# A change to a kernel

A Trainium2 kernel in Tile for eight cores. Each change is traced through the code before it is run; then its result is given, and at the end why.

## The reference

~~~python
import numpy as np
import jax
import jax.numpy as jnp
def _softmax(x, axis=-1):
    return jax.nn.softmax(x, axis=axis)
def _gelu(x):
    return jax.nn.gelu(x, approximate=True)
def _silu(x):
    return jax.nn.silu(x)
def _sigmoid(x):
    return jax.nn.sigmoid(x)
def _layernorm(x, axis=-1, eps=1e-05):
    m = jnp.mean(x, axis=axis, keepdims=True)
    v = jnp.var(x, axis=axis, keepdims=True)
    return (x - m) / jnp.sqrt(v + eps)
def _scatter_add(tgt, idx, src, axis=0):
    return tgt.at[idx].add(src)
def _segment_sum(src, seg, n):
    return jax.ops.segment_sum(src, seg, n)
kernel_name = 'mk_seq_preln_d1_jaxref_r8_9956cf'
def setup_float32(seed: int=0):
    np.random.seed(seed)
    _w = jnp.asarray
    def _L0_attn_setup():
        import jax, jax.numpy as jnp
        import numpy as np
        NUM_HEADS = 16
        EPS = 1e-06
        def _split_heads(t, h):
            b, s, d = t.shape
            return t.reshape(b, s, h, d // h).transpose(0, 2, 1, 3)
        key = jax.random.key(0)
        ks = jax.random.split(key, 6)
        b, s, d = (4, 512, 128)
        scale = 1.0 / np.sqrt(d)
        return {'x': jax.random.normal(ks[0], (b, s, d), dtype=jnp.float32), 'wq': jax.random.normal(ks[1], (d, d), dtype=jnp.float32) * scale, 'wk': jax.random.normal(ks[2], (d, d), dtype=jnp.float32) * scale, 'wv': jax.random.normal(ks[3], (d, d), dtype=jnp.float32) * scale, 'wo': jax.random.normal(ks[4], (d, d), dtype=jnp.float32) * scale, 'bo': jnp.zeros((d,), dtype=jnp.float32)}
    _L0_attn_in = _L0_attn_setup()
    def _L0_ffn_setup():
        import jax, jax.numpy as jnp
        import numpy as np
        D_MODEL = 128
        N_EXPERTS = 16
        TOP_K = 2
        EXPERT_DIM = 128
        SHARED_DIM = 256
        B, T = (2, 128)
        key = jax.random.key(0)
        ks = jax.random.split(key, 7)
        std = 0.02
        return {'x': jax.random.normal(ks[0], (B, T, D_MODEL), dtype=jnp.float32), 'router_w': jax.random.normal(ks[1], (N_EXPERTS, D_MODEL), dtype=jnp.float32) * std, 'gate_up_w': jax.random.normal(ks[2], (N_EXPERTS, D_MODEL, 2 * EXPERT_DIM), dtype=jnp.float32) * std, 'down_w': jax.random.normal(ks[3], (N_EXPERTS, EXPERT_DIM, D_MODEL), dtype=jnp.float32) * std, 'shared_gate_w': jax.random.normal(ks[4], (SHARED_DIM, D_MODEL), dtype=jnp.float32) * std, 'shared_up_w': jax.random.normal(ks[5], (SHARED_DIM, D_MODEL), dtype=jnp.float32) * std, 'shared_down_w': jax.random.normal(ks[6], (D_MODEL, SHARED_DIM), dtype=jnp.float32) * std}
    _L0_ffn_in = _L0_ffn_setup()
    _d = {'L0_attn_x': _L0_attn_in['x'], 'L0_attn_wq': _L0_attn_in['wq'], 'L0_attn_wk': _L0_attn_in['wk'], 'L0_attn_wv': _L0_attn_in['wv'], 'L0_attn_wo': _L0_attn_in['wo'], 'L0_attn_bo': _L0_attn_in['bo'], 'L0_ffn_router_w': _L0_ffn_in['router_w'], 'L0_ffn_gate_up_w': _L0_ffn_in['gate_up_w'], 'L0_ffn_down_w': _L0_ffn_in['down_w'], 'L0_ffn_shared_gate_w': _L0_ffn_in['shared_gate_w'], 'L0_ffn_shared_up_w': _L0_ffn_in['shared_up_w'], 'L0_ffn_shared_down_w': _L0_ffn_in['shared_down_w']}
    _x0 = _d['L0_attn_x']
    _d['L0_attn_x'] = jax.random.normal(jax.random.fold_in(jax.random.key(0), 1), (16, 256, 128), dtype=_x0.dtype)
    del _x0
    return _d
def reference_float32(L0_attn_x, L0_attn_wq, L0_attn_wk, L0_attn_wv, L0_attn_wo, L0_attn_bo, L0_ffn_router_w, L0_ffn_gate_up_w, L0_ffn_down_w, L0_ffn_shared_gate_w, L0_ffn_shared_up_w, L0_ffn_shared_down_w):
    def _L0_attn_ref(x, wq, wk, wv, wo, bo):
        import jax, jax.numpy as jnp
        import numpy as np
        NUM_HEADS = 16
        EPS = 1e-06
        def _split_heads(t, h):
            b, s, d = t.shape
            return t.reshape(b, s, h, d // h).transpose(0, 2, 1, 3)
        h = NUM_HEADS
        q = _split_heads(x @ wq.T, h)
        k = _split_heads(x @ wk.T, h)
        v = _split_heads(x @ wv.T, h)
        qf = jax.nn.elu(q) + 1.0
        kf = jax.nn.elu(k) + 1.0
        k_sum = jnp.sum(kf, axis=-2)
        denom = jnp.sum(qf * k_sum[:, :, None, :], axis=-1, keepdims=True) + EPS
        kv = jnp.einsum('bhsd,bhse->bhde', kf, v)
        q_kv = jnp.einsum('bhsd,bhde->bhse', qf, kv)
        out = q_kv / denom
        b, _, s, dh = out.shape
        out = out.transpose(0, 2, 1, 3).reshape(b, s, h * dh)
        return out @ wo.T + bo
    def _L0_ffn_ref(x, router_w, gate_up_w, down_w, shared_gate_w, shared_up_w, shared_down_w):
        import jax, jax.numpy as jnp
        import numpy as np
        D_MODEL = 128
        N_EXPERTS = 16
        TOP_K = 2
        EXPERT_DIM = 128
        SHARED_DIM = 256
        B, T = (2, 128)
        Bb, Tt, C = x.shape
        N = Bb * Tt
        E = gate_up_w.shape[0]
        logits = jnp.einsum('btc,ec->bte', x, router_w)
        top_vals, top_idx = jax.lax.top_k(logits, TOP_K)
        gates = jax.nn.sigmoid(top_vals)
        xf = x.reshape(N, C)
        sel = top_idx.reshape(N, TOP_K)
        gw = gates.reshape(N, TOP_K)
        w_full = jnp.zeros((N, E), dtype=x.dtype).at[jnp.arange(N)[:, None], sel].add(gw)
        gu = jnp.einsum('nc,ech->neh', xf, gate_up_w)
        gate, up = jnp.split(gu, 2, axis=-1)
        h = jax.nn.silu(gate) * up
        out_all = jnp.einsum('neh,ehc->nec', h, down_w)
        moe = jnp.einsum('ne,nec->nc', w_full, out_all).reshape(Bb, Tt, C)
        sg = jnp.einsum('btc,sc->bts', x, shared_gate_w)
        su = jnp.einsum('btc,sc->bts', x, shared_up_w)
        shared = jnp.einsum('bts,cs->btc', jax.nn.silu(sg) * su, shared_down_w)
        return moe + shared
    x = L0_attn_x
    x = x + _L0_attn_ref(_layernorm(x, axis=-1), L0_attn_wq, L0_attn_wk, L0_attn_wv, L0_attn_wo, L0_attn_bo)
    x = x + _L0_ffn_ref(_layernorm(x, axis=-1), L0_ffn_router_w, L0_ffn_gate_up_w, L0_ffn_down_w, L0_ffn_shared_gate_w, L0_ffn_shared_up_w, L0_ffn_shared_down_w)
    return x
_drawn_inputs = setup_float32
def setup_float32(seed=0):
    import zlib
    import numpy as np
    out = dict(_drawn_inputs(seed))
    spreads = {'L0_attn_bo': (0.0, 0.1)}
    factors = {'L0_attn_wq': 3.425,
     'L0_ffn_router_w': 8.0,
     'L0_ffn_gate_up_w': 8.0,
     'L0_ffn_down_w': 8.0,
     'L0_ffn_shared_gate_w': 6.899,
     'L0_ffn_shared_up_w': 6.837,
     'L0_ffn_shared_down_w': 6.81}
    for name, (base, spread) in spreads.items():
        noise = np.random.default_rng([zlib.crc32(name.encode()), seed]).standard_normal(out[name].shape)
        drawn = base * np.exp(spread * noise) if base else spread * noise
        out[name] = jnp.asarray(drawn.astype(out[name].dtype))
    for name, factor in factors.items():
        out[name] = (out[name] * factor).astype(out[name].dtype)
    return out
def setup_inputs():
    return {k: jnp.asarray(v).astype(jnp.bfloat16) for k, v in setup_float32(0).items()}
def reference(**inputs):
    out = reference_float32(**{k: v.astype(jnp.float32) for k, v in inputs.items()})
    return jax.tree.map(lambda v: v.astype(jnp.bfloat16), out)
~~~

## The kernel

This version passes the check below.

~~~python
from concourse import bass, mybir
from concourse.masks import make_identity
BF = mybir.dt.bfloat16
F32 = mybir.dt.float32
AF = mybir.ActivationFunctionType
OP = mybir.AluOpType
E = 16
EPS_LN = 1e-5
EPS_ATTN = 1e-6
def input_shard_spec():
    return {"L0_attn_x": (("core_a", "core_b", "hbm"), None, None)}
def kernel(tc, ins, outs):
    nc = tc.nc
    x = ins["L0_attn_x"]
    out = outs[0]
    V, S, T, G = nc.vector, nc.scalar, nc.tensor, nc.gpsimd
    with (
        tc.sbuf_pool(name="const", bufs=1) as cp,
        tc.sbuf_pool(name="work", bufs=2) as wp,
        tc.sbuf_pool(name="ffn", bufs=3) as fp,
        tc.psum_pool(name="ps", bufs=6) as pp,
        tc.psum_pool(name="acc", bufs=1) as ap_,
        tc.tile_pool(name="dram", bufs=1, space=bass.MemoryType.DRAM) as dp,
    ):
        S.preload_act_table_set("natural_log_exp_and_others")
        xs = [cp.tile([128, 2, 128], BF, name=f"x{b}") for b in range(2)]
        nc.sync.dma_start(out=xs[0][:], in_=x[0].rearrange("(p j) c -> p j c", p=128))
        wa = cp.tile([128, 4, 128], BF, name="wa")
        S.dma_start(out=wa[:, 0, :], in_=ins["L0_attn_wq"][:, :])
        nc.sync.dma_start(out=wa[:, 1, :], in_=ins["L0_attn_wk"][:, :])
        S.dma_start(out=wa[:, 2, :], in_=ins["L0_attn_wv"][:, :])
        nc.sync.dma_start(out=xs[1][:], in_=x[1].rearrange("(p j) c -> p j c", p=128))
        S.dma_start(out=wa[:, 3, :], in_=ins["L0_attn_wo"][:, :])
        bo2 = cp.tile([1, 2, 128], BF, name="bo2")
        rw = cp.tile([E, 128], BF, name="rw")
        nc.sync.dma_start(out=rw[:], in_=ins["L0_ffn_router_w"][:, :])
        for j in range(2):
            nc.sync.dma_start(out=bo2[:, j, :], in_=ins["L0_attn_bo"][:].rearrange("(o c) -> o c", o=1))
        sg = cp.tile([128, 2, 128], BF, name="sg")
        su = cp.tile([128, 2, 128], BF, name="su")
        sd = cp.tile([128, 256], BF, name="sd")
        nc.sync.dma_start(out=sg[:], in_=ins["L0_ffn_shared_gate_w"].rearrange("(t p) c -> p t c", p=128))
        nc.sync.dma_start(out=su[:], in_=ins["L0_ffn_shared_up_w"].rearrange("(t p) c -> p t c", p=128))
        nc.sync.dma_start(out=sd[:], in_=ins["L0_ffn_shared_down_w"][:, :])
        gu = []
        dn = []
        for q in range(4):
            g_ = cp.tile([128, 4, 256], BF, name=f"gu{q}")
            d_ = cp.tile([128, 4, 128], BF, name=f"dn{q}")
            nc.sync.dma_start(out=g_[:], in_=ins["L0_ffn_gate_up_w"][4 * q : 4 * q + 4].rearrange("e c h -> c e h"))
            nc.sync.dma_start(out=d_[:], in_=ins["L0_ffn_down_w"][4 * q : 4 * q + 4].rearrange("e h c -> h e c"))
            gu.append(g_)
            dn.append(d_)
        idb = cp.tile([128, 128], BF, name="idb")
        idf = cp.tile([128, 128], F32, name="idf")
        make_identity(nc, idf[:])
        V.tensor_copy(idb[:], idf[:])
        mask = cp.tile([128, 2, 16, 8], BF, name="mask")
        V.memset(mask[:], 1.0)
        G.affine_select(out=mask[:], in_=mask[:], pattern=[[0, 2], [-8, 16], [0, 8]], base=0,
                        channel_multiplier=1, compare_op=OP.is_ge, fill=0.0)
        G.affine_select(out=mask[:], in_=mask[:], pattern=[[0, 2], [8, 16], [0, 8]], base=7,
                        channel_multiplier=-1, compare_op=OP.is_ge, fill=0.0)
        ones = cp.tile([1, 256], BF, name="ones")
        V.memset(ones[:], 1.0)
        epsb = cp.tile([128, 1], F32, name="epsb")
        V.memset(epsb[:], EPS_LN)
        epsa = cp.tile([128, 1], F32, name="epsa")
        V.memset(epsa[:], EPS_ATTN)
        neg1 = cp.tile([128, 1], F32, name="neg1")
        V.memset(neg1[:], -1.0)
        vext = []
        for b in range(2):
            v_ = cp.tile([128, 2, 256], BF, name=f"vext{b}")
            V.memset(v_[:, :, 128:256], 1.0)
            vext.append(v_)
        def ps(name):
            return pp.tile([128, 512], F32, name=name, tag="ps")
        def psb(name):
            return pp.tile([128, 1024], BF, name=name, tag="ps")
        wt_ps = psb("wt_ps")
        for i in range(4):
            T.transpose(wt_ps[:, 128 * i : 128 * i + 128], wa[:, i, :], idb[:])
        wt = cp.tile([128, 512], BF, name="wt")
        S.copy(wt[:], wt_ps[:, 0:512])
        sw_ps = psb("sw_ps")
        for i in range(2):
            T.transpose(sw_ps[:, 128 * i : 128 * i + 128], sg[:, i, :], idb[:])
            T.transpose(sw_ps[:, 256 + 128 * i : 384 + 128 * i], su[:, i, :], idb[:])
            T.transpose(sw_ps[:, 512 + 128 * i : 640 + 128 * i], sd[:, 128 * i : 128 * i + 128], idb[:])
        T.transpose(sw_ps[:, 768:784], rw[:], idb[0:E, 0:E])
        sw = cp.tile([128, 768], BF, name="sw")
        V.tensor_copy(sw[:], sw_ps[:, 0:768])
        rwt = cp.tile([128, E], F32, name="rwt")
        V.tensor_copy(rwt[:], sw_ps[:, 768:784])
        acc = [ap_.tile([128, 2, 128], F32, name=f"acc{b}") for b in range(2)]
        wdram = [dp.tile([E, 256], BF, name=f"wdram{b}") for b in range(2)]
        xn2T = [cp.tile([128, 256], BF, name=f"xn2T{b}") for b in range(2)]
        wb = [cp.tile([128, E, 256], BF, name=f"wb{b}") for b in range(2)]
        def layernorm(src, dst, pre):
            st = wp.tile([128, 2, 6], F32, name=pre + "st")
            mv = wp.tile([128, 2, 2], F32, name=pre + "mv")
            for j in range(2):
                V.bn_stats(st[:, j, :], src[:, j, :])
            for j in range(2):
                V.bn_aggr(mv[:, j, :], st[:, j, :])
            r = wp.tile([128, 2], F32, name=pre + "r")
            S.activation(r[:], mv[:, :, 1], AF.Ln, bias=epsb[:])
            S.activation(r[:], r[:], AF.Exp, scale=-0.5)
            for j in range(2):
                V.tensor_scalar(dst[:, j, :], src[:, j, :], mv[:, j, 0:1], r[:, j : j + 1], OP.subtract, OP.mult)
        def attention(b):
            xb = xs[b]
            xn = wp.tile([128, 2, 128], BF, name="xn")
            layernorm(xb, xn, "l1")
            tp = psb("tp")
            for j in range(2):
                T.transpose(tp[:, 128 * j : 128 * j + 128], xn[:, j, :], idb[:])
            xnT = wp.tile([128, 256], BF, name="xnT")
            S.copy(xnT[:], tp[:, 0:256])
            qp = ps("qp")
            T.matmul(qp[:, 0:256], ones[:, 0:128], ones[:], start=True, stop=False)
            T.matmul(qp[:, 0:256], wt[:, 0:128], xnT[:], start=False, stop=True)
            kv = ps("kv")
            for j in range(2):
                T.matmul(kv[:, 256 * j : 256 * j + 256], xnT[:, 128 * j : 128 * j + 128], wt[:, 128:384], start=True, stop=True)
            kv3 = kv[:].rearrange("p (j f) -> p j f", j=2)
            ek = wp.tile([128, 2, 128], BF, name="ek")
            eq = wp.tile([128, 256], BF, name="eq")
            k1 = wp.tile([128, 2, 128], BF, name="k1")
            S.activation(ek[:], kv3[:, :, 0:128], AF.Exp)
            V.tensor_scalar(ek[:], ek[:], 1.0, None, OP.min)
            kf = wp.tile([128, 2, 128], BF, name="kf")
            V.scalar_tensor_tensor(kf[:], kv3[:, :, 0:128], 1.0, ek[:], OP.add, OP.max)
            S.copy(vext[b][:, :, 0:128], kv3[:, :, 128:256])
            S.activation(eq[:], qp[:, 0:256], AF.Exp, bias=neg1[:])
            qf = wp.tile([128, 256], BF, name="qf")
            V.scalar_tensor_tensor(qf[:], eq[:], 1.0, qp[:, 0:256], OP.min, OP.max)
            kvs = ps("kvs")
            for j in range(2):
                T.matmul(kvs[:, 0:256], kf[:, j, :], vext[b][:, j, :], start=(j == 0), stop=(j == 1))
            bd = wp.tile([128, 256], BF, name="bd")
            V.tensor_tensor(bd[:], kvs[:, 0:256], mask[:].rearrange("p a h d -> p (a h d)"), OP.mult)
            den = ps("den")
            T.matmul(den[:, 0:256], bd[:, 128:256], qf[:], start=True, stop=True)
            num = ps("num")
            T.matmul(num[:, 0:256], bd[:, 0:128], qf[:], start=True, stop=True)
            ld = wp.tile([128, 256], F32, name="ld")
            S.activation(ld[:], den[:, 0:256], AF.Ln, bias=epsa[:])
            S.activation(ld[:], ld[:], AF.Exp, scale=-1.0)
            at = wp.tile([128, 256], BF, name="at")
            V.tensor_tensor(at[:], num[:, 0:256], ld[:], OP.mult)
            a = acc[b]
            T.matmul(a[:].rearrange("p j c -> p (j c)"), idb[:], xb[:].rearrange("p j c -> p (j c)"), start=True, stop=False, skip_group_check=True)
            T.matmul(a[:].rearrange("p j c -> p (j c)"), ones[:, 0:128], bo2[:].rearrange("p j c -> p (j c)"), start=False, stop=False, skip_group_check=True)
            for j in range(2):
                T.matmul(a[:, j, :], at[:, 128 * j : 128 * j + 128], wt[:, 384:512], start=False, stop=(j == 1), skip_group_check=True)
            xn2 = wp.tile([128, 2, 128], F32, name="xn2")
            layernorm(a, xn2, "l2")
            tp2 = ps("tp2")
            for j in range(2):
                T.transpose(tp2[:, 128 * j : 128 * j + 128], xn2[:, j, :], idf[:])
            xf = wp.tile([128, 256], F32, name="xf")
            V.tensor_copy(xf[:], tp2[:, 0:256])
            S.copy(xn2T[b][:], tp2[:, 0:256])
            lg = ps("lg")
            for j in range(2):
                T.matmul(lg[:, E * j : E * j + E], xf[:, 128 * j : 128 * j + 128], rwt[:], start=True, stop=True)
            sgm = wp.tile([128, 2 * E], F32, name="sgm")
            S.activation(sgm[:], lg[:, 0 : 2 * E], AF.Exp, scale=-1.0)
            m8 = wp.tile([128, 2, 8], F32, name="m8")
            for j in range(2):
                V.max(m8[:, j, :], lg[:, E * j : E * j + E])
            V.tensor_scalar(sgm[:], sgm[:], 1.0, None, OP.add)
            V.reciprocal(sgm[:], sgm[:])
            w = wp.tile([128, 2, E], BF, name="w")
            for j in range(2):
                V.scalar_tensor_tensor(w[:, j, :], lg[:, E * j : E * j + E], m8[:, j, 1:2], sgm[:, E * j : E * j + E], OP.is_ge, OP.mult)
            wtp = psb("wtp")
            for j in range(2):
                T.transpose(wtp[0:E, 128 * j : 128 * j + 128], w[:, j, :], idb[:])
            wT = wp.tile([E, 256], BF, name="wT")
            V.tensor_copy(wT[:], wtp[0:E, 0:256])
            nc.sync.dma_start(out=wdram[b][:], in_=wT[:])
            src = wdram[b][:].rearrange("(o e) t -> o e t", o=1)
            for h in range(4):
                nc.sync.dma_start(out=wb[b][:, 4 * h : 4 * h + 4, :], in_=src[:, 4 * h : 4 * h + 4, :].to_broadcast([128, 4, 256]))
        def ffn_pair(b, gw, uw, dw, urhs):
            g = ps("g")
            u = ps("u")
            for i in range(2):
                T.matmul(g[:, 256 * i : 256 * i + 256], gw[i], xn2T[b][:], start=True, stop=True)
            for i in range(2):
                T.matmul(u[:, 256 * i : 256 * i + 256], uw[i], urhs[i], start=True, stop=True)
            s = fp.tile([128, 512], BF, name="s")
            S.activation(s[:], g[:], AF.Silu)
            h = fp.tile([128, 512], BF, name="h")
            V.tensor_tensor(h[:], u[:], s[:], OP.mult)
            for i in range(2):
                for j in range(2):
                    T.matmul(acc[b][:, j, :], h[:, 256 * i + 128 * j : 256 * i + 128 * j + 128], dw[i], start=False, stop=True, skip_group_check=True)
        def ffn(b):
            ffn_pair(b, [sw[:, 128 * i : 128 * i + 128] for i in range(2)],
                     [sw[:, 256 + 128 * i : 384 + 128 * i] for i in range(2)],
                     [sw[:, 512 + 128 * i : 640 + 128 * i] for i in range(2)],
                     [xn2T[b][:]] * 2)
            for pr in range(8):
                q, e0 = pr // 2, 2 * (pr % 2)
                xw = fp.tile([128, 2, 256], BF, name="xw", bufs=4)
                eng = V if pr % 2 else G
                eng.tensor_tensor(xw[:], xn2T[b][:].rearrange("p (o t) -> p o t", o=1).to_broadcast([128, 2, 256]),
                                  wb[b][:, 2 * pr : 2 * pr + 2, :], OP.mult)
                ffn_pair(b, [gu[q][:, e0 + i, 0:128] for i in range(2)],
                         [gu[q][:, e0 + i, 128:256] for i in range(2)],
                         [dn[q][:, e0 + i, :] for i in range(2)],
                         [xw[:, i, :] for i in range(2)])
        res = [cp.tile([128, 256], BF, name=f"res{b}") for b in range(2)]
        every = [cp.tile([128, 8, 256], BF, name=f"every{b}") for b in range(2)]
        attention(0)
        attention(1)
        with tc.collective(replica_groups=[list(range(8))], shared_outs=[every[0][:], every[1][:]], sems=2) as cc:
            for b in range(2):
                ffn(b)
                S.copy(res[b][:], acc[b][:].rearrange("p j c -> p (j c)"))
                inc = cc.remote_dma_broadcast_einops(every[b][:], res[b][:], remote_sem=cc.sems[b], repeat="R p f -> S p R f")
                cc.wait_inc(cc.sems[b], inc, acquire=[every[b][:]])
                nc.sync.dma_start(
                    out=out.rearrange("(r b) (p j) c -> b p r (j c)", b=2, j=2)[b],
                    in_=every[b][:],
                )
~~~

## The check

Each version is built for the chip and then run in the instruction-level simulator with its race detector on. The run must end, and the outputs must be finite and agree with the reference within bounds. A version can fail by a data race, a semaphore race, a deadlock, NaN or inf, wrong values, a read of memory that it has not written, or a refusal by the build. The simulator fills memory that was never written with NaN and refuses most reads of bytes that still belong to an earlier tile. Tile gives a tile its slot at its first write; tiles of one tag take their slots in the order in which the code first writes them, while other ready work may be reordered; a deadlock over slots is found when the kernel is built.

## Change 1, to the kernel above

~~~diff
--- before.py
+++ after.py
@@ -1,12 +1,14 @@
 from concourse import bass, mybir
-from concourse.masks import make_identity
 BF = mybir.dt.bfloat16
+FH = mybir.dt.float16
 F32 = mybir.dt.float32
 AF = mybir.ActivationFunctionType
 OP = mybir.AluOpType
+ET = mybir.EngineType
 E = 16
 EPS_LN = 1e-5
 EPS_ATTN = 1e-6
+SC = 1.0 / 256.0
 def input_shard_spec():
     return {"L0_attn_x": (("core_a", "core_b", "hbm"), None, None)}
 def kernel(tc, ins, outs):
@@ -17,210 +19,278 @@
     with (
         tc.sbuf_pool(name="const", bufs=1) as cp,
         tc.sbuf_pool(name="work", bufs=2) as wp,
-        tc.sbuf_pool(name="ffn", bufs=3) as fp,
+        tc.sbuf_pool(name="ffn", bufs=4) as fp,
         tc.psum_pool(name="ps", bufs=6) as pp,
         tc.psum_pool(name="acc", bufs=1) as ap_,
         tc.tile_pool(name="dram", bufs=1, space=bass.MemoryType.DRAM) as dp,
     ):
-        S.preload_act_table_set("natural_log_exp_and_others")
-        xs = [cp.tile([128, 2, 128], BF, name=f"x{b}") for b in range(2)]
-        nc.sync.dma_start(out=xs[0][:], in_=x[0].rearrange("(p j) c -> p j c", p=128))
-        wa = cp.tile([128, 4, 128], BF, name="wa")
-        S.dma_start(out=wa[:, 0, :], in_=ins["L0_attn_wq"][:, :])
-        nc.sync.dma_start(out=wa[:, 1, :], in_=ins["L0_attn_wk"][:, :])
-        S.dma_start(out=wa[:, 2, :], in_=ins["L0_attn_wv"][:, :])
-        nc.sync.dma_start(out=xs[1][:], in_=x[1].rearrange("(p j) c -> p j c", p=128))
-        S.dma_start(out=wa[:, 3, :], in_=ins["L0_attn_wo"][:, :])
-        bo2 = cp.tile([1, 2, 128], BF, name="bo2")
-        rw = cp.tile([E, 128], BF, name="rw")
-        nc.sync.dma_start(out=rw[:], in_=ins["L0_ffn_router_w"][:, :])
-        for j in range(2):
-            nc.sync.dma_start(out=bo2[:, j, :], in_=ins["L0_attn_bo"][:].rearrange("(o c) -> o c", o=1))
-        sg = cp.tile([128, 2, 128], BF, name="sg")
-        su = cp.tile([128, 2, 128], BF, name="su")
-        sd = cp.tile([128, 256], BF, name="sd")
-        nc.sync.dma_start(out=sg[:], in_=ins["L0_ffn_shared_gate_w"].rearrange("(t p) c -> p t c", p=128))
-        nc.sync.dma_start(out=su[:], in_=ins["L0_ffn_shared_up_w"].rearrange("(t p) c -> p t c", p=128))
-        nc.sync.dma_start(out=sd[:], in_=ins["L0_ffn_shared_down_w"][:, :])
-        gu = []
-        dn = []
-        for q in range(4):
-            g_ = cp.tile([128, 4, 256], BF, name=f"gu{q}")
-            d_ = cp.tile([128, 4, 128], BF, name=f"dn{q}")
-            nc.sync.dma_start(out=g_[:], in_=ins["L0_ffn_gate_up_w"][4 * q : 4 * q + 4].rearrange("e c h -> c e h"))
-            nc.sync.dma_start(out=d_[:], in_=ins["L0_ffn_down_w"][4 * q : 4 * q + 4].rearrange("e h c -> h e c"))
-            gu.append(g_)
-            dn.append(d_)
-        idb = cp.tile([128, 128], BF, name="idb")
-        idf = cp.tile([128, 128], F32, name="idf")
-        make_identity(nc, idf[:])
-        V.tensor_copy(idb[:], idf[:])
-        mask = cp.tile([128, 2, 16, 8], BF, name="mask")
-        V.memset(mask[:], 1.0)
-        G.affine_select(out=mask[:], in_=mask[:], pattern=[[0, 2], [-8, 16], [0, 8]], base=0,
-                        channel_multiplier=1, compare_op=OP.is_ge, fill=0.0)
-        G.affine_select(out=mask[:], in_=mask[:], pattern=[[0, 2], [8, 16], [0, 8]], base=7,
-                        channel_multiplier=-1, compare_op=OP.is_ge, fill=0.0)
-        ones = cp.tile([1, 256], BF, name="ones")
-        V.memset(ones[:], 1.0)
-        epsb = cp.tile([128, 1], F32, name="epsb")
-        V.memset(epsb[:], EPS_LN)
-        epsa = cp.tile([128, 1], F32, name="epsa")
-        V.memset(epsa[:], EPS_ATTN)
-        neg1 = cp.tile([128, 1], F32, name="neg1")
-        V.memset(neg1[:], -1.0)
-        vext = []
-        for b in range(2):
-            v_ = cp.tile([128, 2, 256], BF, name=f"vext{b}")
-            V.memset(v_[:, :, 128:256], 1.0)
-            vext.append(v_)
-        def ps(name):
-            return pp.tile([128, 512], F32, name=name, tag="ps")
-        def psb(name):
-            return pp.tile([128, 1024], BF, name=name, tag="ps")
-        wt_ps = psb("wt_ps")
-        for i in range(4):
-            T.transpose(wt_ps[:, 128 * i : 128 * i + 128], wa[:, i, :], idb[:])
-        wt = cp.tile([128, 512], BF, name="wt")
-        S.copy(wt[:], wt_ps[:, 0:512])
-        sw_ps = psb("sw_ps")
-        for i in range(2):
-            T.transpose(sw_ps[:, 128 * i : 128 * i + 128], sg[:, i, :], idb[:])
-            T.transpose(sw_ps[:, 256 + 128 * i : 384 + 128 * i], su[:, i, :], idb[:])
-            T.transpose(sw_ps[:, 512 + 128 * i : 640 + 128 * i], sd[:, 128 * i : 128 * i + 128], idb[:])
-        T.transpose(sw_ps[:, 768:784], rw[:], idb[0:E, 0:E])
-        sw = cp.tile([128, 768], BF, name="sw")
-        V.tensor_copy(sw[:], sw_ps[:, 0:768])
-        rwt = cp.tile([128, E], F32, name="rwt")
-        V.tensor_copy(rwt[:], sw_ps[:, 768:784])
-        acc = [ap_.tile([128, 2, 128], F32, name=f"acc{b}") for b in range(2)]
-        wdram = [dp.tile([E, 256], BF, name=f"wdram{b}") for b in range(2)]
-        xn2T = [cp.tile([128, 256], BF, name=f"xn2T{b}") for b in range(2)]
-        wb = [cp.tile([128, E, 256], BF, name=f"wb{b}") for b in range(2)]
-        def layernorm(src, dst, pre):
-            st = wp.tile([128, 2, 6], F32, name=pre + "st")
-            mv = wp.tile([128, 2, 2], F32, name=pre + "mv")
-            for j in range(2):
-                V.bn_stats(st[:, j, :], src[:, j, :])
-            for j in range(2):
-                V.bn_aggr(mv[:, j, :], st[:, j, :])
-            r = wp.tile([128, 2], F32, name=pre + "r")
-            S.activation(r[:], mv[:, :, 1], AF.Ln, bias=epsb[:])
-            S.activation(r[:], r[:], AF.Exp, scale=-0.5)
-            for j in range(2):
-                V.tensor_scalar(dst[:, j, :], src[:, j, :], mv[:, j, 0:1], r[:, j : j + 1], OP.subtract, OP.mult)
-        def attention(b):
-            xb = xs[b]
-            xn = wp.tile([128, 2, 128], BF, name="xn")
-            layernorm(xb, xn, "l1")
-            tp = psb("tp")
-            for j in range(2):
-                T.transpose(tp[:, 128 * j : 128 * j + 128], xn[:, j, :], idb[:])
-            xnT = wp.tile([128, 256], BF, name="xnT")
-            S.copy(xnT[:], tp[:, 0:256])
-            qp = ps("qp")
-            T.matmul(qp[:, 0:256], ones[:, 0:128], ones[:], start=True, stop=False)
-            T.matmul(qp[:, 0:256], wt[:, 0:128], xnT[:], start=False, stop=True)
-            kv = ps("kv")
-            for j in range(2):
-                T.matmul(kv[:, 256 * j : 256 * j + 256], xnT[:, 128 * j : 128 * j + 128], wt[:, 128:384], start=True, stop=True)
-            kv3 = kv[:].rearrange("p (j f) -> p j f", j=2)
-            ek = wp.tile([128, 2, 128], BF, name="ek")
-            eq = wp.tile([128, 256], BF, name="eq")
-            k1 = wp.tile([128, 2, 128], BF, name="k1")
-            S.activation(ek[:], kv3[:, :, 0:128], AF.Exp)
-            V.tensor_scalar(ek[:], ek[:], 1.0, None, OP.min)
-            kf = wp.tile([128, 2, 128], BF, name="kf")
-            V.scalar_tensor_tensor(kf[:], kv3[:, :, 0:128], 1.0, ek[:], OP.add, OP.max)
-            S.copy(vext[b][:, :, 0:128], kv3[:, :, 128:256])
-            S.activation(eq[:], qp[:, 0:256], AF.Exp, bias=neg1[:])
-            qf = wp.tile([128, 256], BF, name="qf")
-            V.scalar_tensor_tensor(qf[:], eq[:], 1.0, qp[:, 0:256], OP.min, OP.max)
-            kvs = ps("kvs")
-            for j in range(2):
-                T.matmul(kvs[:, 0:256], kf[:, j, :], vext[b][:, j, :], start=(j == 0), stop=(j == 1))
-            bd = wp.tile([128, 256], BF, name="bd")
-            V.tensor_tensor(bd[:], kvs[:, 0:256], mask[:].rearrange("p a h d -> p (a h d)"), OP.mult)
-            den = ps("den")
-            T.matmul(den[:, 0:256], bd[:, 128:256], qf[:], start=True, stop=True)
-            num = ps("num")
-            T.matmul(num[:, 0:256], bd[:, 0:128], qf[:], start=True, stop=True)
-            ld = wp.tile([128, 256], F32, name="ld")
-            S.activation(ld[:], den[:, 0:256], AF.Ln, bias=epsa[:])
-            S.activation(ld[:], ld[:], AF.Exp, scale=-1.0)
-            at = wp.tile([128, 256], BF, name="at")
-            V.tensor_tensor(at[:], num[:, 0:256], ld[:], OP.mult)
-            a = acc[b]
-            T.matmul(a[:].rearrange("p j c -> p (j c)"), idb[:], xb[:].rearrange("p j c -> p (j c)"), start=True, stop=False, skip_group_check=True)
-            T.matmul(a[:].rearrange("p j c -> p (j c)"), ones[:, 0:128], bo2[:].rearrange("p j c -> p (j c)"), start=False, stop=False, skip_group_check=True)
-            for j in range(2):
-                T.matmul(a[:, j, :], at[:, 128 * j : 128 * j + 128], wt[:, 384:512], start=False, stop=(j == 1), skip_group_check=True)
-            xn2 = wp.tile([128, 2, 128], F32, name="xn2")
-            layernorm(a, xn2, "l2")
-            tp2 = ps("tp2")
-            for j in range(2):
-                T.transpose(tp2[:, 128 * j : 128 * j + 128], xn2[:, j, :], idf[:])
-            xf = wp.tile([128, 256], F32, name="xf")
-            V.tensor_copy(xf[:], tp2[:, 0:256])
-            S.copy(xn2T[b][:], tp2[:, 0:256])
-            lg = ps("lg")
-            for j in range(2):
-                T.matmul(lg[:, E * j : E * j + E], xf[:, 128 * j : 128 * j + 128], rwt[:], start=True, stop=True)
-            sgm = wp.tile([128, 2 * E], F32, name="sgm")
-            S.activation(sgm[:], lg[:, 0 : 2 * E], AF.Exp, scale=-1.0)
-            m8 = wp.tile([128, 2, 8], F32, name="m8")
-            for j in range(2):
-                V.max(m8[:, j, :], lg[:, E * j : E * j + E])
-            V.tensor_scalar(sgm[:], sgm[:], 1.0, None, OP.add)
-            V.reciprocal(sgm[:], sgm[:])
-            w = wp.tile([128, 2, E], BF, name="w")
-            for j in range(2):
-                V.scalar_tensor_tensor(w[:, j, :], lg[:, E * j : E * j + E], m8[:, j, 1:2], sgm[:, E * j : E * j + E], OP.is_ge, OP.mult)
-            wtp = psb("wtp")
-            for j in range(2):
-                T.transpose(wtp[0:E, 128 * j : 128 * j + 128], w[:, j, :], idb[:])
-            wT = wp.tile([E, 256], BF, name="wT")
-            V.tensor_copy(wT[:], wtp[0:E, 0:256])
-            nc.sync.dma_start(out=wdram[b][:], in_=wT[:])
-            src = wdram[b][:].rearrange("(o e) t -> o e t", o=1)
-            for h in range(4):
-                nc.sync.dma_start(out=wb[b][:, 4 * h : 4 * h + 4, :], in_=src[:, 4 * h : 4 * h + 4, :].to_broadcast([128, 4, 256]))
-        def ffn_pair(b, gw, uw, dw, urhs):
-            g = ps("g")
-            u = ps("u")
-            for i in range(2):
-                T.matmul(g[:, 256 * i : 256 * i + 256], gw[i], xn2T[b][:], start=True, stop=True)
-            for i in range(2):
-                T.matmul(u[:, 256 * i : 256 * i + 256], uw[i], urhs[i], start=True, stop=True)
-            s = fp.tile([128, 512], BF, name="s")
-            S.activation(s[:], g[:], AF.Silu)
-            h = fp.tile([128, 512], BF, name="h")
-            V.tensor_tensor(h[:], u[:], s[:], OP.mult)
-            for i in range(2):
-                for j in range(2):
-                    T.matmul(acc[b][:, j, :], h[:, 256 * i + 128 * j : 256 * i + 128 * j + 128], dw[i], start=False, stop=True, skip_group_check=True)
-        def ffn(b):
-            ffn_pair(b, [sw[:, 128 * i : 128 * i + 128] for i in range(2)],
-                     [sw[:, 256 + 128 * i : 384 + 128 * i] for i in range(2)],
-                     [sw[:, 512 + 128 * i : 640 + 128 * i] for i in range(2)],
-                     [xn2T[b][:]] * 2)
-            for pr in range(8):
-                q, e0 = pr // 2, 2 * (pr % 2)
-                xw = fp.tile([128, 2, 256], BF, name="xw", bufs=4)
-                eng = V if pr % 2 else G
-                eng.tensor_tensor(xw[:], xn2T[b][:].rearrange("p (o t) -> p o t", o=1).to_broadcast([128, 2, 256]),
-                                  wb[b][:, 2 * pr : 2 * pr + 2, :], OP.mult)
-                ffn_pair(b, [gu[q][:, e0 + i, 0:128] for i in range(2)],
-                         [gu[q][:, e0 + i, 128:256] for i in range(2)],
-                         [dn[q][:, e0 + i, :] for i in range(2)],
-                         [xw[:, i, :] for i in range(2)])
         res = [cp.tile([128, 256], BF, name=f"res{b}") for b in range(2)]
         every = [cp.tile([128, 8, 256], BF, name=f"every{b}") for b in range(2)]
-        attention(0)
-        attention(1)
-        with tc.collective(replica_groups=[list(range(8))], shared_outs=[every[0][:], every[1][:]], sems=2) as cc:
+        with (
+            tc.collective(replica_groups=[list(range(8))], shared_outs=[every[0][:], every[1][:]], sems=2) as cc,
+            tc.manual_schedule(engines={ET.PE, ET.Activation, ET.DVE, ET.Pool, ET.SP}),
+        ):
+            def ps(name):
+                return pp.tile([128, 512], F32, name=name, tag="ps")
+            def psh(name):
+                return pp.tile([128, 1024], FH, name=name, tag="ps")
+            xs = [cp.tile([128, 2, 128], BF, name=f"x{b}") for b in range(2)]
+            wa = cp.tile([128, 4, 128], BF, name="wa")
+            bo1 = cp.tile([1, 128], BF, name="bo1")
+            rw = cp.tile([E, 128], BF, name="rw")
+            sg = cp.tile([128, 2, 128], BF, name="sg")
+            su = cp.tile([128, 2, 128], BF, name="su")
+            sd = cp.tile([128, 256], BF, name="sd")
+            gu = [cp.tile([128, 4, 256], BF, name=f"gu{q}") for q in range(4)]
+            dn = [cp.tile([128, 4, 128], BF, name=f"dn{q}") for q in range(4)]
             for b in range(2):
-                ffn(b)
+                nc.sync.dma_start(out=xs[b][:], in_=x[b].rearrange("(p j) c -> p j c", p=128))
+            S.dma_start(out=wa[:, 1, :], in_=ins["L0_attn_wk"][:, :])
+            S.dma_start(out=wa[:, 2, :], in_=ins["L0_attn_wv"][:, :])
+            S.dma_start(out=wa[:, 0, :], in_=ins["L0_attn_wq"][:, :])
+            S.preload_act_table_set("natural_log_exp_and_others")
+            nc.sync.dma_start(out=wa[:, 3, :], in_=ins["L0_attn_wo"][:, :])
+            nc.sync.dma_start(out=bo1[:], in_=ins["L0_attn_bo"][:].rearrange("(o c) -> o c", o=1))
+            nc.sync.dma_start(out=rw[:], in_=ins["L0_ffn_router_w"][:, :])
+            nc.sync.dma_start(out=sg[:], in_=ins["L0_ffn_shared_gate_w"].rearrange("(t p) c -> p t c", p=128))
+            nc.sync.dma_start(out=su[:], in_=ins["L0_ffn_shared_up_w"].rearrange("(t p) c -> p t c", p=128))
+            nc.sync.dma_start(out=sd[:], in_=ins["L0_ffn_shared_down_w"][:, :])
+            for q in range(4):
+                nc.sync.dma_start(out=gu[q][:], in_=ins["L0_ffn_gate_up_w"][4 * q : 4 * q + 4].rearrange("e c h -> c e h"))
+                nc.sync.dma_start(out=dn[q][:], in_=ins["L0_ffn_down_w"][4 * q : 4 * q + 4].rearrange("e h c -> h e c"))
+            idh = cp.tile([128, 128], FH, name="idh")
+            G.memset(idh[:], 1.0)
+            G.affine_select(out=idh[:], in_=idh[:], pattern=[[-1, 128]], base=0, channel_multiplier=1,
+                            compare_op=OP.is_equal, fill=0.0)
+            zz = cp.tile([128, 512], FH, name="zz")
+            V.memset(zz[:], 0.0)
+            mask = cp.tile([128, 2, 16, 8], FH, name="mask")
+            G.memset(mask[:], SC)
+            G.affine_select(out=mask[:], in_=mask[:], pattern=[[0, 2], [-8, 16], [0, 8]], base=0,
+                            channel_multiplier=1, compare_op=OP.is_ge, fill=0.0)
+            G.affine_select(out=mask[:], in_=mask[:], pattern=[[0, 2], [8, 16], [0, 8]], base=7,
+                            channel_multiplier=-1, compare_op=OP.is_ge, fill=0.0)
+            ones = cp.tile([1, 256], BF, name="ones")
+            V.memset(ones[:], 1.0)
+            kone = cp.tile([1, 2, 128], BF, name="kone")
+            V.memset(kone[:, 0, :], 1.0)
+            V.memset(kone[:, 1, :], 0.0)
+            epsb = cp.tile([128, 1], F32, name="epsb")
+            V.memset(epsb[:], EPS_LN)
+            epsa = cp.tile([128, 1], F32, name="epsa")
+            V.memset(epsa[:], EPS_ATTN * SC)
+            mhalf = cp.tile([128, 2], F32, name="mhalf")
+            V.memset(mhalf[:], -0.5)
+            neg1 = cp.tile([128, 1], F32, name="neg1")
+            V.memset(neg1[:], -1.0)
+            vext = []
+            for b in range(2):
+                v_ = cp.tile([128, 2, 256], FH, name=f"vext{b}")
+                V.memset(v_[:, :, 128:256], 1.0)
+                vext.append(v_)
+            def warm(n, cols=512):
+                d = ps("dummy")
+                for _ in range(n):
+                    T.matmul(d[:, 0:cols], zz[:, 0:128], zz[:, 0:cols], start=True, stop=True)
+            warm(4)
+            acc = [ap_.tile([128, 2, 128], F32, name=f"acc{b}") for b in range(2)]
+            wdram = [dp.tile([E, 256], FH, name=f"wdram{b}") for b in range(2)]
+            xn2T = [cp.tile([128, 256], FH, name=f"xn2T{b}") for b in range(2)]
+            wb = [cp.tile([128, E, 256], FH, name=f"wb{b}") for b in range(2)]
+            def W(shape, dt, name):
+                return [wp.tile(shape, dt, name=name) for _ in range(2)]
+            B2 = range(2)
+            st = W([128, 2, 6], F32, "st")
+            mv = W([128, 2, 2], F32, "mv")
+            r1 = W([128, 2], F32, "r1")
+            xn = W([128, 2, 128], FH, "xn")
+            def stats(src, b, st_, mv_):
+                for j in range(2):
+                    V.bn_stats(st_[b][:, j, :], src[b][:, j, :])
+                for j in range(2):
+                    V.bn_aggr(mv_[b][:, j, :], st_[b][:, j, :])
+            for b in B2:
+                stats(xs, b, st, mv)
+                S.activation(r1[b][:], mv[b][:, :, 1], AF.Ln, bias=epsb[:])
+                S.activation(r1[b][:], r1[b][:], AF.Exp, scale=-0.5)
+            for b in B2:
+                for j in range(2):
+                    V.tensor_scalar(xn[b][:, j, :], xs[b][:, j, :], mv[b][:, j, 0:1], r1[b][:, j : j + 1], OP.subtract, OP.mult)
+            wt = cp.tile([128, 512], BF, name="wt")
+            wt_ps = ps("wt_ps")
+            for i, src in enumerate((1, 2, 0)):
+                T.matmul(wt_ps[:, 128 * i : 128 * i + 128], wa[:, src, :], idh[:], start=True, stop=True)
+            S.copy(wt[:, 0:384], wt_ps[:, 0:384])
+            qp, kv, xnT = [None] * 2, [None] * 2, W([128, 256], FH, "xnT")
+            for b in B2:
+                qp[b] = ps("qp")
+                kv[b] = ps("kv")
+                T.matmul(qp[b][:, 0:256], ones[:, 0:128], ones[:], start=True, stop=False)
+                for j in range(2):
+                    T.matmul(kv[b][:, 256 * j : 256 * j + 256], ones[:, 0:128], kone[:].rearrange("o f c -> o (f c)"), start=(j == 0), stop=False, skip_group_check=True)
+            tp = [None] * 2
+            for b in B2:
+                tp[b] = psh("tp")
+                for j in range(2):
+                    T.transpose(tp[b][:, 128 * j : 128 * j + 128], xn[b][:, j, :], idh[:])
+                S.copy(xnT[b][:], tp[b][:, 0:256])
+                for j in range(2):
+                    T.matmul(kv[b][:, 256 * j : 256 * j + 256], xnT[b][:, 128 * j : 128 * j + 128], wt[:, 0:256], start=False, stop=(j == 1), skip_group_check=True)
+                T.matmul(qp[b][:, 0:256], wt[:, 256:384], xnT[b][:], start=False, stop=True)
+            wo_ps = ps("wo_ps")
+            T.matmul(wo_ps[:, 0:128], wa[:, 3, :], idh[:], start=True, stop=True)
+            kv3 = [kv[b][:].rearrange("p (j f) -> p j f", j=2) for b in B2]
+            ek = W([128, 2, 128], F32, "ek")
+            kf = W([128, 2, 128], FH, "kf")
+            eq = W([128, 256], F32, "eq")
+            qf = W([128, 256], FH, "qf")
+            kvs = [None] * 2
+            for b in B2:
+                S.activation(ek[b][:], kv3[b][:, :, 0:128], AF.Exp, bias=neg1[:])
+                S.activation(eq[b][:], qp[b][:, 0:256], AF.Exp, bias=neg1[:])
+                V.tensor_copy(vext[b][:, :, 0:128], kv3[b][:, :, 128:256])
+                V.scalar_tensor_tensor(kf[b][:], ek[b][:], 1.0, kv3[b][:, :, 0:128], OP.min, OP.max)
+                V.scalar_tensor_tensor(qf[b][:], eq[b][:], 1.0, qp[b][:, 0:256], OP.min, OP.max)
+            S.copy(wt[:, 384:512], wo_ps[:, 0:128])
+            bd = W([128, 256], FH, "bd")
+            for b in B2:
+                kvs[b] = ps("kvs")
+                for j in range(2):
+                    T.matmul(kvs[b][:, 0:256], kf[b][:, j, :], vext[b][:, j, :], start=(j == 0), stop=(j == 1))
+                V.tensor_tensor(bd[b][:], kvs[b][:, 0:256], mask[:].rearrange("p a h d -> p (a h d)"), OP.mult)
+            def prefill(b):
+                a2 = acc[b][:].rearrange("p j c -> p (j c)")
+                T.matmul(a2, idh[:], xs[b][:].rearrange("p j c -> p (j c)"), start=True, stop=False, skip_group_check=True)
+                for j in B2:
+                    T.matmul(acc[b][:, j, :], ones[:, 0:128], bo1[:], start=False, stop=False, skip_group_check=True)
+            den, num = [None] * 2, [None] * 2
+            ld = W([128, 256], F32, "ld")
+            at = W([128, 256], FH, "at")
+            x1T = [None] * 2
+            prefill(0)
+            for b in B2:
+                den[b], num[b] = ps("den"), ps("num")
+                T.matmul(den[b][:, 0:256], bd[b][:, 128:256], qf[b][:], start=True, stop=True)
+                T.matmul(num[b][:, 0:256], bd[b][:, 0:128], qf[b][:], start=True, stop=True)
+                S.activation(ld[b][:], den[b][:, 0:256], AF.Ln, bias=epsa[:])
+                S.activation(ld[b][:], ld[b][:], AF.Exp, scale=-1.0)
+            S.preload_act_table_set("silu_and_others")
+            prefill(1)
+            rst = cp.tile([E, 6], F32, name="rst")
+            rmv = cp.tile([E, 2], F32, name="rmv")
+            rwc = cp.tile([E, 128], F32, name="rwc")
+            idf = cp.tile([E, E], F32, name="idf")
+            for b in B2:
+                V.tensor_tensor(at[b][:], num[b][:, 0:256], ld[b][:], OP.mult)
+            V.bn_stats(rst[:], rw[:])
+            V.bn_aggr(rmv[:], rst[:])
+            V.tensor_scalar(rwc[:], rw[:], rmv[:, 0:1], 0.5, OP.subtract, OP.mult)
+            V.tensor_copy(idf[:], idh[0:E, 0:E])
+            rw_ps = ps("rw_ps")
+            T.transpose(rw_ps[:, 0:E], rwc[:], idf[:])
+            rwt = cp.tile([128, E], F32, name="rwt")
+            V.tensor_copy(rwt[:], rw_ps[:, 0:E])
+            for b in B2:
+                for j in range(2):
+                    T.matmul(acc[b][:, j, :], at[b][:, 128 * j : 128 * j + 128], wt[:, 384:512], start=False, stop=(j == 1), skip_group_check=True)
+                x1T[b] = ps("x1T")
+                T.matmul(x1T[b][:, 0:256], bo1[:], ones[:], start=True, stop=False, skip_group_check=True)
+                for j in range(2):
+                    T.matmul(x1T[b][:, 128 * j : 128 * j + 128], xs[b][:, j, :], idh[:], start=False, stop=False, skip_group_check=True)
+                T.matmul(x1T[b][:, 0:256], wt[:, 384:512], at[b][:], start=False, stop=True, skip_group_check=True)
+            sw_ps = [ps("sw_ps"), ps("sw_ps2")]
+            sw = cp.tile([128, 768], BF, name="sw")
+            for i in range(2):
+                T.matmul(sw_ps[0][:, 128 * i : 128 * i + 128], sg[:, i, :], idh[:], start=True, stop=True)
+                T.matmul(sw_ps[0][:, 256 + 128 * i : 384 + 128 * i], su[:, i, :], idh[:], start=True, stop=True)
+                T.matmul(sw_ps[1][:, 128 * i : 128 + 128 * i], sd[:, 128 * i : 128 * i + 128], idh[:], start=True, stop=True)
+            st2 = W([128, 2, 6], F32, "st2")
+            mv2 = W([128, 2, 2], F32, "mv2")
+            r2 = W([128, 2], F32, "r2")
+            xn2 = W([128, 2, 128], FH, "xn2")
+            xf = W([128, 256], F32, "xf")
+            th = W([128, 2 * E], F32, "th")
+            m8 = W([128, 2, 8], F32, "m8")
+            wg = W([128, 2, E], FH, "wg")
+            wT = W([E, 256], FH, "wT")
+            lg = [None] * 2
+            tp2 = [None] * 2
+            wtp = [None] * 2
+            for b in B2:
+                stats(acc, b, st2, mv2)
+                V.tensor_scalar(r2[b][:], mv2[b][:, :, 1], EPS_LN, None, OP.add)
+                G.tensor_tensor(r2[b][:], r2[b][:], mhalf[:], OP.pow)
+                S.copy(xf[b][:], x1T[b][:, 0:256])
+            S.copy(sw[:, 0:512], sw_ps[0][:])
+            S.copy(sw[:, 512:768], sw_ps[1][:, 0:256])
+            for b in B2:
+                for j in range(2):
+                    V.tensor_scalar(xn2[b][:, j, :], acc[b][:, j, :], mv2[b][:, j, 0:1], r2[b][:, j : j + 1], OP.subtract, OP.mult)
+                lg[b] = ps("lg")
+                for j in range(2):
+                    T.matmul(lg[b][:, E * j : E * j + E], xf[b][:, 128 * j : 128 * j + 128], rwt[:], start=True, stop=True)
+                tp2[b] = psh("tp2")
+                for j in range(2):
+                    T.transpose(tp2[b][:, 128 * j : 128 * j + 128], xn2[b][:, j, :], idh[:])
+                S.copy(xn2T[b][:], tp2[b][:, 0:256])
+                for j in range(2):
+                    S.activation(th[b][:, E * j : E * j + E], lg[b][:, E * j : E * j + E], AF.Tanh, scale=r2[b][:, j : j + 1])
+                for j in range(2):
+                    V.max(m8[b][:, j, :], lg[b][:, E * j : E * j + E])
+                V.tensor_scalar(th[b][:], th[b][:], 0.5, 0.5, OP.mult, OP.add)
+                for j in range(2):
+                    V.scalar_tensor_tensor(wg[b][:, j, :], lg[b][:, E * j : E * j + E], m8[b][:, j, 1:2], th[b][:, E * j : E * j + E], OP.is_ge, OP.mult)
+                wtp[b] = psh("wtp")
+                for j in range(2):
+                    T.transpose(wtp[b][0:E, 128 * j : 128 * j + 128], wg[b][:, j, :], idh[:])
+                V.tensor_copy(wT[b][:], wtp[b][0:E, 0:256])
+                nc.sync.dma_start(out=wdram[b][:], in_=wT[b][:])
+                src = wdram[b][:].rearrange("(o e) t -> o e t", o=1)
+                for h in range(4):
+                    nc.sync.dma_start(out=wb[b][:, 4 * h : 4 * h + 4, :], in_=src[:, 4 * h : 4 * h + 4, :].to_broadcast([128, 4, 256]))
+            seq = [(0, -1), (1, -1)] + [(0, p) for p in range(8)] + [(1, p) for p in range(8)]
+            n = len(seq)
+            xw = [None] * n
+            hh = [None] * n
+            def weights(k):
+                b, p = seq[k]
+                if p < 0:
+                    return ([sw[:, 128 * i : 128 * i + 128] for i in range(2)],
+                            [sw[:, 256 + 128 * i : 384 + 128 * i] for i in range(2)],
+                            [sw[:, 512 + 128 * i : 640 + 128 * i] for i in range(2)])
+                q, e0 = p // 2, 2 * (p % 2)
+                return ([gu[q][:, e0 + i, 0:128] for i in range(2)],
+                        [gu[q][:, e0 + i, 128:256] for i in range(2)],
+                        [dn[q][:, e0 + i, :] for i in range(2)])
+            def make_xw(k):
+                b, p = seq[k]
+                if p < 0:
+                    xw[k] = None
+                    return
+                xw[k] = fp.tile([128, 2, 256], FH, name="xw")
+                eng = V if p % 2 else G
+                eng.tensor_tensor(xw[k][:], xn2T[b][:].rearrange("p (o t) -> p o t", o=1).to_broadcast([128, 2, 256]),
+                                  wb[b][:, 2 * p : 2 * p + 2, :], OP.mult)
+            def front(k):
+                b, p = seq[k]
+                gw, uw, _ = weights(k)
+                g, u = ps("g"), ps("u")
+                for i in range(2):
+                    T.matmul(g[:, 256 * i : 256 * i + 256], gw[i], xn2T[b][:], start=True, stop=True)
+                for i in range(2):
+                    rhs = xw[k][:, i, :] if p >= 0 else xn2T[b][:]
+                    T.matmul(u[:, 256 * i : 256 * i + 256], uw[i], rhs, start=True, stop=True)
+                s = fp.tile([128, 512], BF, name="s")
+                S.activation(s[:], g[:], AF.Silu)
+                hh[k] = fp.tile([128, 512], BF, name="h")
+                V.tensor_tensor(hh[k][:], u[:], s[:], OP.mult)
+            def down(k):
+                b, p = seq[k]
+                _, _, dw = weights(k)
+                for i in range(2):
+                    for j in range(2):
+                        T.matmul(acc[b][:, j, :], hh[k][:, 256 * i + 128 * j : 256 * i + 128 * j + 128], dw[i], start=False, stop=True, skip_group_check=True)
+            def send(b):
                 S.copy(res[b][:], acc[b][:].rearrange("p j c -> p (j c)"))
                 inc = cc.remote_dma_broadcast_einops(every[b][:], res[b][:], remote_sem=cc.sems[b], repeat="R p f -> S p R f")
                 cc.wait_inc(cc.sems[b], inc, acquire=[every[b][:]])
@@ -228,3 +298,16 @@
                     out=out.rearrange("(r b) (p j) c -> b p r (j c)", b=2, j=2)[b],
                     in_=every[b][:],
                 )
+            LA, LD = 2, 2
+            for k in range(LA):
+                make_xw(k)
+            for k in range(n + LD):
+                if k < n:
+                    if k + LA < n:
+                        make_xw(k + LA)
+                    front(k)
+                if k >= LD:
+                    down(k - LD)
+                    if k - LD == 9:
+                        send(0)
+            send(1)
~~~

### Trace

1. Hunks in order.
 - Header: `FH`, `ET` and `SC` are added and `make_identity` is dropped.
 - Pools: `ffn` goes from 3 to 4 slots. `ps` stays at 6 banks and `acc` at 2.
 - Body: everything moves inside `tc.collective` and `tc.manual_schedule` over five engines, with both batches interleaved. New tiles are, among others, `bo1`, `idh`, `zz`, `kone`, `mhalf`, `rwc`, `idf`, `x1T` and `dummy`. Many BF tiles become FH.
 - Router: logits now come from `x1T` with centred weights, then a Tanh. `r2` comes from a GpSimd `pow`.
 - FFN: a software pipeline `seq` of 18 entries with LA = LD = 2, where `send(0)` sits inside.

2. Names and first writers.
 - `idh` is written by `G.memset` and `G.affine_select` with value p - i and `is_equal`, so the diagonal keeps 1.0.
 - `idf` is copied from `idh[0:E, 0:E]`.
 - `mhalf`, `neg1`, `epsa`, `epsb`, `zz`, `ones` and `kone` (both halves) are all memset before use.
 - `W(...)` makes two tiles per name from `wp` with bufs=2, so neither batch evicts the other.

3. Does the reordered `wt` still match its slices? `for i, src in enumerate((1, 2, 0))` puts k, v, q in columns 0:128, 128:256, 256:384. The kv matmul takes `wt[:, 0:256]`, the q matmul `wt[:, 256:384]`, and wo goes to 384:512 through `wo_ps`. The out projection reads 384:512. Consistent.

4. PSUM bits of `kv`. At j=0 the ones matmul has `start=True` and clears the whole bank. At j=1 `start=False` meets clear bits in columns 256:512 and overwrites. Both projections then use `start=False` on set bits and add. The Trainium skill's PSUM page says `first_mm` clears the whole 2 KiB bank and that a matmul without it overwrites clear elements, so one start per bank is right here. `kone` adds 1 to the k columns and 0 to the v columns. All 512 columns are written.
 - `x1T`: one start over 0:256, then two half-range adds and one full add.
 - `acc`: start over 256 columns, bias halves, projection halves, and later `down` adds. No second start touches an open sum.
 - `lg` uses two starts in one bank, but each half is a single finished matmul, and only the bits are cleared.

5. Attention arithmetic. `kf` = max(min(exp(k+1-1), 1), k+1) equals elu+1, and `qf` likewise. The mask carries 1/256, so num and den are both divided by 256, and `EPS_ATTN * SC` matches. Does fp16 lose anything? `bd` holds means over 256 tokens, of order 1. `qf` reaches perhaps 20. Exponentials stay F32 until clipped to 1. A den that vanishes would need all 8 features of a head to be very negative together, which q with a spread near 3.4 makes negligible. The range holds.

6. Router arithmetic. `rwc` = (rw - mean)*0.5 per expert, over its 128 channels. Then x1·rwc = 0.5·(x1 - mean(x1))·rw, and with scale r2 Tanh receives logit/2, so 0.5·tanh+0.5 is the sigmoid. Comparing unscaled `lg` with `m8[..., 1:2]` is valid because r2 is positive for each token. `x1T` is built from bo (`bo1` against `ones`), xs transposed, and wo against `at`, so it equals `acc` transposed, with columns 128*j + p as elsewhere. `lg` is an F32 by F32 matmul, so top-2 choices keep precision.

7. Operand legality.
 - Transposes of `xn`, `xn2` and `wg` write FH PSUM from FH with the FH `idh`. `rwc` goes F32 to F32 with a 16 by 16 identity.
 - Matmuls mix BF and FH operands, for example `wa` with `idh`. The Trainium skill does not say that two 16-bit formats may not meet, and no printed line settles it; a small residual risk remains.
 - `scalar_tensor_tensor` for `kf`, `qf` and `wg` has one PSUM tensor input each. `at` reads `num` in PSUM and `ld` in SBUF.
 - GpSimd touches only SBUF: `r2`, `mhalf`, `xw`, masks. The legality of `OP.pow` there is not settled by a printed line either.
 - Vector's two-SBUF-input `xw` starts both inputs at partition 0, so no quadrant mismatch.

8. Slots of `ps` under fixed program order.
 - First writes: dummy, wt_ps, qp0, kv0, qp1, kv1 fill six.
 - tp0 needs dummy, whose only accessors are earlier PE matmuls. tp1 needs wt_ps, freed by `S.copy(wt[:, 0:384])`, which precedes `S.copy(xnT...)` on ACT. wo_ps needs tp0, freed by the xnT0 copy.
 - kvs0 takes tp1's slot. kvs1 follows the release of a qp/kv pair or wo_ps, all traced earlier.
 - den0, num0, den1, num1 make four live, and rw_ps is the fifth. x1T0 is the sixth. x1T1 waits for den or num, released by Ln or `at`, which do not depend on later PE work.
 - sw_ps and sw_ps2 follow. The F32 copies of x1T precede the xn2T copies on ACT, so lg, tp2 and wtp find slots.

9. Can in-order engines still block in a ring? PE's rw_ps waits for V's `rwc`, which sits behind at0 and at1. Those wait for ACT's ld1, which needs den1, earlier on PE than rw_ps. Then `wtp0` on PE waits for V's wg0, which needs th0 on ACT, which needs lg0, earlier on PE. V's r2 add, G's pow and V's xn2 go one way. No ring.

10. FFN loop.
 - k=0: make_xw(2) on G, front(0). k=1: make_xw(3) on V waits for wb0's DMA, which is fed by wT0, earlier on V. k=2: front(2), down(0).
 - Middle k=11: make_xw(13), front(11), down(9), then `send(0)`. Entries 0 and 2 to 9 are all of batch 0, so acc0 is complete.
 - Last k=19: down(17), then send(1).
 - Live at once: `xw` at most 3 of 4, `h` at most 3 of 4. g and u take two of six banks per step, and front(k) waits only on front(k-3)'s Silu and product.

11. Collective. Each batch has its own `cc.sems[b]`, own `res` and own `every`. Every core issues send 0 before any wait of batch 1, so a wait for peers on any queue is met by work those peers reach independently. Output DMAs read `every[b]` after `wait_inc` with `acquire`. How the collective's entry signals fit a manual schedule is not printed.

12. Shared readers. ACT and V both read kv, qp, lg and acc. `manual_schedule` fixes order, and nothing printed removes dependency tracking between engines on one bank. ACT table: Ln and Exp end before `silu_and_others`, and Tanh and Silu come after. The skill's ScalarE page says a back-end pass places a load before any activation needing one, so a wrong preload would cost time only.

13. Weighing. No certain fault was met. The riskiest new access is the interleaved `kv` accumulation, closed by `start=(j == 0)`. Remaining doubt lies in the mixed 16-bit matmuls and GpSimd `pow` at build. The forecast is a pass.

Verdict before the run: it passes the check (chance of passing: 84 in 100).

### Result

The version passed the check.

## Why change 1 passed

A near version produced NaN or inf:

~~~text
concourse.bass_interp.WorkerFailure: Worker process crashed during simulation: 1 (exit code 1), 2 (exit code 1), 3 (exit code 1), 4 (exit code 1), 5 (exit code 1), 6 (exit code 1), 7 (exit code 1), 8 (exit code 1)
Worker 1 raised bass_rust.NonfiniteError: eq_257 has 149 nonfinite elements, 0.4547119140625%
(The other workers' errors are in this exception's `raised`, and on stderr.)
~~~

From that version to this one:

~~~diff
--- before.py
+++ after.py
@@ -141,7 +141,7 @@
             T.matmul(wo_ps[:, 0:128], wa[:, 3, :], idh[:], start=True, stop=True)
             kv3 = [kv[b][:].rearrange("p (j f) -> p j f", j=2) for b in B2]
-            ek = W([128, 2, 128], FH, "ek")
+            ek = W([128, 2, 128], F32, "ek")
             kf = W([128, 2, 128], FH, "kf")
-            eq = W([128, 256], FH, "eq")
+            eq = W([128, 256], F32, "eq")
             qf = W([128, 256], FH, "qf")
             kvs = [None] * 2
~~~

The easiest place to break was the exponential before its clip. `S.activation(eq[b][:], qp[b][:, 0:256], AF.Exp, bias=neg1[:])` writes exp(q) unclipped, since the prefilled one and the bias cancel. The minimum with 1 comes only in a later instruction, `V.scalar_tensor_tensor(qf[b][:], eq[b][:], 1.0, ...)`. The factor 3.425 on `L0_attn_wq` spreads q widely, and above q of about 11.1 exp(q) passes 65504, the largest finite fp16 value.

The line `eq = W([128, 256], F32, "eq")` holds such values. In the near version it reads `FH`, and the run reports `eq_257 has 149 nonfinite elements`. 149 of 128 × 256 = 32768 is 0.4547%, one whole `eq` tile. The message names `eq` and no instruction, but the printed code writes `eq` only with this Exp. `ek` has the same form; the near version held it in `FH` too and did not report it, so its overflow is not shown.

The old kernel kept `eq` and `ek` in `BF`, whose range is that of fp32; moving the attention tiles to fp16 opened the risk. The rule comes from the fp16 format and the message: the check counts an intermediate inf as a failure, although the clip would map it to 1.

On a chip. No chip run of this version is shown, and a pass in the simulator leaves that open.

The trace in hindsight. The forecast was right. Step 5 decided it: "Exponentials stay F32 until clipped to 1" is the reason that held, though step 13 named the `kv` accumulation as riskiest. False: step 1's "New tiles are", which lists `idf`; the old kernel has `idf`, now shrunk from [128, 128] to [E, E]. False: step 10's "front(k) waits only on front(k-3)"; fronts 0 to 2 have no such predecessor and take banks of earlier `ps` tiles, and front(2) waits for `xw[2]`, hence for `wb[0]`. Step 5's "perhaps 20" was a guess. Step 11 leaves entry signals to unprinted lines. The pass settles step 7's doubts for build and simulator: mixed BF and FH matmuls, and `OP.pow` on GpSimd.

To carry over. When a change moves intermediates from bf16 to fp16, check each tile that holds an exponential before its clip against 65504, using the input scale factors. A later minimum does not save a check that inspects the intermediate.
